# A change to a kernel

A Trainium2 kernel in raw Bass. Each change is traced through the code before it is run; then its result is given, and at the end why.

## The inputs

From the reference program:

~~~python
kernel_name = 'mk_perceiver_d1_seqx_r2_0cf77b'
~~~

The reference program's inputs, by name, type and shape:

~~~text
x: float32 [64, 32, 512]
ctx_1024: float32 [64, 257, 512]
L0_xattn_Wq: float32 [512, 512]
L0_xattn_Wk: float32 [512, 512]
L0_xattn_Wv: float32 [512, 512]
L0_xattn_Wo: float32 [512, 512]
L0_attn_Wq: float32 [2048, 512]
L0_attn_Wk: float32 [2048, 512]
L0_attn_Wv: float32 [2048, 512]
L0_attn_Wo: float32 [512, 2048]
L0_attn_lambda_q1: float32 [8, 128]
L0_attn_lambda_k1: float32 [8, 128]
L0_attn_lambda_q2: float32 [8, 128]
L0_attn_lambda_k2: float32 [8, 128]
L0_attn_rms_scale: float32 [256]
L0_ffn_gate_w: float32 [2, 512]
L0_ffn_w1: float32 [2, 512, 2048]
L0_ffn_b1: float32 [2, 2048]
L0_ffn_w2: float32 [2, 2048, 512]
L0_ffn_b2: float32 [2, 512]
L0_ffn_sw1: float32 [512, 2048]
L0_ffn_sb1: float32 [2048]
L0_ffn_sw2: float32 [2048, 512]
L0_ffn_sb2: float32 [512]
~~~

## The kernel

This version passes the check below. Parts that the changes do not touch are left out, as marked.

~~~python
from contextlib import ExitStack
import math
import concourse.bass as bass
from concourse import mybir
ALU = mybir.AluOpType
ACT = mybir.ActivationFunctionType
AX = mybir.AxisListType
F32 = mybir.dt.float32
F32R = mybir.dt.float32r
BF16 = mybir.dt.bfloat16
U32 = mybir.dt.uint32
P = 128
# ... lines 13 to 21 left out
GROUPS = TOKENS // GROUP
GT = GROUP // P
# ... lines 24 to 36 left out
CHUNKS_PER_EXPERT = HIDDEN // HC
# ... lines 38 to 593 left out
def block_c(nc, sb, pb, sem, io, x, ident, xt_hi, xt_lo):
# ... lines 595 to 725 left out
    def stages(eng, stage):
# ... lines 727 to 731 left out
        for g in range(1, GROUPS):
            stage(HEADS - 1, g, final=True)
    with nc.Block() as block:
# ... lines 735 to 745 left out
        def _(gp):
# ... lines 747 to 749 left out
            def stage(h, g, first=False, final=False):
# ... lines 751 to 753 left out
                if g == GROUPS - 1 and not final:
# ... lines 755 to 759 left out
        def _(act):
# ... lines 761 to 793 left out
            def stage(h, g, first=False, final=False):
# ... lines 795 to 805 left out
                if g == GROUPS - 1 and not final:
# ... lines 807 to 813 left out
                if g == GROUPS - 1 and not final:
# ... lines 815 to 821 left out
        def _(pe):
# ... lines 823 to 885 left out
            def stage(h, g, first=False, final=False):
# ... lines 887 to 911 left out
        def _(dve):
# ... lines 913 to 956 left out
            def stage(h, g, first=False, final=False):
# ... lines 958 to 1034 left out
def rotated(eng, outer, inner, stage):
# ... lines 1036 to 1041 left out
    for b in range(1, inner):
        stage(outer - 1, b, final=True)
def shared_ffn(nc, sb, pb, sem, name, x, xt_hi, xt_lo, b1_all, weights, io, k0, chunk0, chunks, extra):
# ... lines 1045 to 1050 left out
    o_added = sem(name + "_o_added")
    O_CREDIT = 2
    last = k0 > 0
    def beside(engine, eng, point, plain=True):
        if plain and engine in extra:
            extra[engine](eng, point, o_added, O_CREDIT)
    with nc.Block() as block:
# ... lines 1058 to 1068 left out
        def _(gp):
            def stage(c, g, first=False, final=False):
                for m in range(HT):
                    hid.pool_lo(gp, c * GROUPS + g, m, g % 2)
                beside("gpsimd", gp, g, first or final)
# ... lines 1074 to 1077 left out
        def _(act):
            def stage(c, g, first=False, final=False):
# ... lines 1080 to 1084 left out
                if g == GROUPS - 1 and not (final and last):
                    w1.split_hi(act, c + k0 + 1, shared=k0 > 0)
                beside("scalar", act, g, first or final)
# ... lines 1088 to 1091 left out
        def _(pe):
            def output(c, n, g):
# ... lines 1094 to 1096 left out
                for s in range(GT):
                    pe.wait_ge(o_added, GT * n + s + 1)
                    three_pass(pe, out_ps[s % 2][:, :], hid.terms(g % 2, s, w2)).then_inc(o_done, 1)
            def stage(c, g, first=False, final=False):
# ... lines 1101 to 1106 left out
                beside("tensor", pe, g, first or final)
# ... lines 1108 to 1113 left out
        def _(dve):
            def add(n, g):
                for s in range(GT):
                    dve.wait_ge(o_done, GT * n + s + 1)
                    dve.tensor_tensor(x[:, g * GT + s, :], out_ps[s % 2][:, :], x[:, g * GT + s, :], ALU.add).then_inc(o_added, 1)
                    beside("vector", dve, "step", chunks == 1)
            def stage(c, g, first=False, final=False):
# ... lines 1121 to 1132 left out
                if g == GROUPS - 1 and not (final and last):
# ... lines 1134 to 1136 left out
                beside("vector", dve, g, first or final)
            dve.sem_inc(o_added, O_CREDIT)
# ... lines 1139 to 1142 left out
def block_d(nc, sb, pb, sem, io, x, ident, xt_hi, xt_lo):
# ... lines 1144 to 1266 left out
    with ExitStack() as part:
# ... lines 1268 to 1296 left out
        def sync_beside(sp, point, o_added, credit):
            if point == "start":
# ... lines 1299 to 1307 left out
        def pool_beside(gp, point, o_added, credit):
            def load(g):
                gp.dma_start(rows_now[:, :, :], rows_v[:, g * GT:(g + 1) * GT, :]).then_inc(dispatch_loaded, 16)
            if point == "start":
                gp.memset(ones[:, :], 1.0).then_inc(slot_consts_loaded, 16)
                load(0)
            if point == 0:
# ... lines 1315 to 1317 left out
            if point in range(GROUPS):
                gp.wait_ge(dispatch_loaded, 16 * (point + 1))
                for s in range(GT):
                    t = point * GT + s
                    gp.indirect_dma_start(io["xn_slots"], bass.IndirectOffsetOnAxis(slots[:, t:t + 1], 0), rows_now[:, s, :], None)\
                        .then_inc(scattered, 16)
                if point + 1 < GROUPS:
                    gp.wait_ge(scattered, 16 * GT * (point + 1))
                    load(point + 1)
# ... lines 1327 to 1330 left out
            if point == "end":
                gp.wait_ge(w1.lo_ready, 2)
                w1.gather(gp, io["w1"], w_index[:, 0, 1:2])
        def scalar_beside(act, point, o_added, credit):
            if point == "start":
                act.wait_ge(score_step, 2)
                act.activation(gate_all[:, :, :], gate_all[:, :, :], ACT.Exp).then_inc(gate_exp, 1)
            if point == "end":
                act.wait_ge(idle_done, 2)
                act.activation(idle[1][:, :], idle_ps[1][:, :], ACT.Copy).then_inc(idle_read, 1)
        def tensor_beside(pe, point, o_added, credit):
            if point == 0:
# ... lines 1343 to 1346 left out
            if point == "end":
# ... lines 1348 to 1350 left out
        def vector_beside(dve, point, o_added, credit):
# ... lines 1352 to 1367 left out
            if point == "step":
                idle_sum(next(idle_tiles))
            own_step, own_base = own_start, 0
            if point == "start":
# ... lines 1372 to 1388 left out
            if point == 0:
# ... lines 1390 to 1400 left out
                chained(dve.tensor_copy(slots[:, :], slot_f[:, :]))
                dve.tensor_copy(free_slots[:, :], free_f[:, :])
                chained(dve.tensor_scalar(w_index_f[:, :, :], is_second[:, :, 0:1].broadcast_to([P, SLOT_GROUPS, CHUNKS_PER_EXPERT]),
                                          float(CHUNKS_PER_EXPERT * P), None, ALU.mult))
                chained(dve.tensor_tensor(w_index_f[:, :, :], w_index_f[:, :, :],
                                          w_base.unsqueeze(1).broadcast_to([P, SLOT_GROUPS, CHUNKS_PER_EXPERT]), ALU.add))
                dve.tensor_copy(w_index[:, :, :], w_index_f[:, :, :]).then_inc(slots_ready, 1)
                for g in range(SLOT_GROUPS):
                    ins = dve.tensor_scalar(b1_slots[:, g, :, :], b1_all[:, 0:CHUNKS_PER_EXPERT, :], is_second[:, g, 1:2],
                                            None, ALU.mult)
                chained(ins)
                for g in range(SLOT_GROUPS):
                    ins = dve.scalar_tensor_tensor(b1_slots[:, g, :, :], b1_all[:, CHUNKS_PER_EXPERT:2 * CHUNKS_PER_EXPERT, :],
                                                   is_second[:, g, 0:1], b1_slots[:, g, :, :], ALU.mult, ALU.add)
                chained(ins)
        own_start, own_slots = sem("own_start"), sem("own_slots")
        extra = {"sync": sync_beside, "gpsimd": pool_beside, "scalar": scalar_beside, "tensor": tensor_beside,
                 "vector": vector_beside}
        shared_ffn(nc, psb, ppb, sem, "s0", x, xt_hi, xt_lo, b1_all, weights, io, 0, SHARED0, 1, extra)
    with ExitStack() as part:
        def psb(name, shape, dt=F32):
            return part.enter_context(nc.sbuf_tensor(name, shape, dt))
        def ppb(name, shape, dt=F32):
            return part.enter_context(nc.psum_tensor(name, shape, dt))
        hid = Hidden("r", psb, ppb, sem)
        C = CHUNKS_PER_EXPERT
        STAGES = SLOT_GROUPS * C
        xs = psb("xs_hi", [P, KT, GROUP], F32R), psb("xs_lo", [P, KT, GROUP], F32R)
        b1_now = [psb(f"r_b1_now{i}", [P, HT]) for i in range(2)]
        index_now = [psb(f"index_now{i}", [P, 1], U32) for i in range(2)]
        expert_now = psb("expert_now", [P, 2])
        turned = ppb("r_turned", [P, KT, P])
        out_ps = [ppb(f"r_out_ps{i}", [P, D]) for i in range(GT)]
        turn_done = sem("r_turn_done")
        xs_hi_ready = sem("xs_hi_ready")
        xs_lo_ready = sem("xs_lo_ready")
        b1_ready = sem("r_b1_ready")
        index_ready = [sem(f"index_ready{i}") for i in range(2)]
        o_done = sem("r_o_done")
        o_read = sem("r_o_read")
        READ_CREDIT = GT
        idle_chain = sem("idle_chain")
        out_stored = sem("out_stored")
        gather_turn = sem("gather_turn")
        last_but_one = sem("last_but_one")
        with nc.Block() as block:
            @block.sync
            def _(sp):
                def store(g):
                    sp.wait_ge(idle_chain, g * 2 + 2)
                    sp.dma_start(out_slots_v[:, bass.ds(g * GT, GT), :], rows_now[:, :, :]).then_inc(out_stored, 16)
                def load(g):
                    sp.dma_start(rows_now[:, :, :], slots_v[:, bass.ds(g * GT, GT), :]).then_inc(rows_loaded, 16)
                sp.wait_ge(turn_done, GT)
                load(1)
                with sp.Fori(0, SLOT_GROUPS - 2) as g:
                    store(g)
                    sp.wait_ge(out_stored, g * 16 + 16)
                    load(g + 2)
                store(SLOT_GROUPS - 2)
                sp.wait_ge(w1.lo_ready, STAGES + 1)
                w1.load(sp, io["w1"], SHARED0 + 1)
                sp.wait_ge(w2.lo_ready, STAGES + 1)
                w2.load(sp, io["w2"], SHARED0 + 1)
                store(SLOT_GROUPS - 1)
                sp.wait_ge(out_stored, 16 * SLOT_GROUPS)
            @block.gpsimd
            def _(gp):
                def stage(g, c, first=False, final=False):
                    n = g * C + c
                    for m in range(HT):
                        hid.pool_lo(gp, n, m, c % 2)
                        if m == 1:
                            gp.wait_ge(index_ready[1], n + 1)
                            gp.sem_inc(gather_turn, 1)
                            w2.gather(gp, io["w2"], index_now[1][:, :])
                    if not (final and c >= C - 2):
                        gp.wait_ge(index_ready[0], n + 1)
                        gp.sem_inc(gather_turn, 1)
                        w1.gather(gp, io["w1"], index_now[0][:, :])
# ... lines 1481 to 1488 stand in the diff
                    n = g * C + c
                    for m in range(HT):
# ... lines 1491 to 1500 stand in the diff
            @block.tensor
            def _(pe):
                def turn(g, s, first=False):
                    if not first or s:
                        pe.wait_ge(xs_lo_ready, g * GT + s)
                    for k in range(KT):
                        mm = pe.transpose(turned[:, k, :], rows_now[:, s, k * P:(k + 1) * P], ident[:, :])
                    mm.then_inc(turn_done, 1)
                def output(n, g, c, turning=False, mark=False):
                    pe.wait_ge(w2.lo_ready, n + 2)
                    pe.wait_ge(hid.lo_ready, HT * n + HT)
                    if turning:
                        pe.wait_ge(rows_loaded, 16 * (g + 2))
                    for s in range(GT):
                        if turning:
                            turn(g + 1, s)
                        if c == 0:
                            pe.wait_ge(o_read, GT * g + s + 1)
                        mm = three_pass(pe, out_ps[s][:, :], hid.terms(c % 2, s, w2), start=c == 0, stop=c == C - 1)
                        if c == C - 1:
                            mm.then_inc(o_done, 1)
                    if mark:
                        mm.then_inc(last_but_one, 1)
                def stage(g, c, first=False, final=False):
                    n = g * C + c
                    pe.wait_ge(w1.lo_ready, n + 2)
                    if c == 0:
                        pe.wait_ge(xs_lo_ready, g * GT + GT)
                    for m in range(HT):
                        hid.product(pe, n, m, w1, lambda k: (xs[0][:, k, :], xs[1][:, k, :]), first)
                    if not first:
                        output(n - 1, g if c else g - 1, (c - 1) % C, turning=c == C - 1 and not final,
                               mark=c == C - 1 and final)
                pe.wait_ge(rows_loaded, 16)
                for s in range(GT):
                    turn(0, s, first=True)
                rotated(pe, SLOT_GROUPS, C, stage)
# ... lines 1538 to 1545 stand in the diff
                def biases(n, g, c):
                    dve.tensor_scalar(b1_now[c % 2][:, :], b1_slots[:, bass.ds(g, 1), c, :].rearrange("p a n -> p (a n)"), 1.0, None, ALU.mult)\
                        .then_inc(b1_ready, 1)
                def index(i, g, c):
                    dve.tensor_scalar(index_now[i][:, :], w_index[:, bass.ds(g, 1), c], 1.0, None, ALU.mult).then_inc(index_ready[i], 1)
                def evacuate(g):
                    dve.tensor_copy(expert_now[:, :], is_second[:, bass.ds(g, 1), :].rearrange("p a n -> p (a n)"))\
                        .then_inc(idle_chain, 1)
                    dve.wait_ge(idle_chain, g * 2 + 1)
                    for s in range(GT):
                        dve.wait_ge(o_done, g * GT + s + 1)
                        dve.scalar_tensor_tensor(rows_now[:, s, :], idle[1][:, :], expert_now[:, 1:2], out_ps[s][:, :],
                                                 ALU.mult, ALU.add).then_inc(o_read, 1)
                    dve.wait_ge(o_read, g * GT + GT + READ_CREDIT)
                    for s in range(GT):
                        ins = dve.scalar_tensor_tensor(rows_now[:, s, :], idle[0][:, :], expert_now[:, 0:1], rows_now[:, s, :],
                                                       ALU.mult, ALU.add)
                    ins.then_inc(idle_chain, 1)
                def stage(g, c, first=False, final=False):
                    n = g * C + c
                    dve.wait_ge(b1_ready, n + 1)
                    for m in range(HT):
                        hid.vector_relu(dve, n, m, b1_now[c % 2], first)
                        if m == 1:
                            if not first:
# ... lines 1571 to 1589 stand in the diff
                evacuate(SLOT_GROUPS - 1)
    routed_in = [rows_now, sb("routed_in", [P, GT, D])]
    fetched = [sem(f"fetched{i}") for i in range(2)]
    routed_added = sem("routed_added")
    stored = sem("stored")
    out_v = io["out"].rearrange("(t p) d -> p t d", p=P)
    rest = CHUNKS_PER_EXPERT - 1
    def sync_last(sp, point, o_added, credit):
        if point == "start":
            return
        for g in range(GROUPS):
            sp.wait_ge(routed_added, GT * (g + 1))
            sp.wait_ge(o_added, GT * (GROUPS * (rest - 1) + g + 1) + credit)
            sp.dma_start(out_v[:, g * GT:(g + 1) * GT, :], x[:, g * GT:(g + 1) * GT, :]).then_inc(stored, 16)
        sp.wait_ge(stored, 16 * GROUPS)
    def pool_last(gp, point, o_added, credit):
        groups = {"start": (0, 1), 1: (2,), 2: (3,)}.get(point, ())
        for g in groups:
            if g >= 2:
                gp.wait_ge(routed_added, GT * (g - 1))
            for s in range(GT):
                t = g * GT + s
# ... lines 1612 to 1624 stand in the diff
    import numpy as np
    p = np.arange(P)[:, None]
    token = np.arange(TILES)[None, :] * P + p
    least = np.broadcast_to(TOKENS - GROUP * np.arange(SLOT_GROUPS)[None, :], (P, SLOT_GROUPS))
    rows = np.arange(CHUNKS_PER_EXPERT)[None, :] * P + p
    return np.concatenate([token, SLOTS - 1 - token, least, rows], 1).astype(np.float32)
def build(nc, io):
    with ExitStack() as ctx:
        def sem(name):
            return ctx.enter_context(nc.semaphore(name))
        def cross_sem(name):
            cross_sems.append(nc.alloc_semaphore(name))
            return cross_sems[-1]
        cross_sems = []
        def scope():
            stack = ctx.enter_context(ExitStack())
            def sb(name, shape, dt=F32):
                return stack.enter_context(nc.sbuf_tensor(name, shape, dt))
            def pb(name, shape, dt=F32):
                return stack.enter_context(nc.psum_tensor(name, shape, dt))
            return stack, sb, pb
        _, sb, pb = scope()
        x = sb("x_res", [P, TILES, D])
        ident = sb("ident", [P, P])
        const_loaded = cross_sem("const_loaded")
        cross, csb, cpb = scope()
        cos_k, sin_k = csb("cos_k", [P, TK]), csb("sin_k", [P, TK])
        key_last, value_last = csb("key_last", [P, KT, BATCH]), csb("value_last", [P, KT, BATCH])
        ctx_raw = [csb(f"ctx_raw{i}", [P, KT, 2 * TKM]) for i in range(2)]
        ctx_loaded = [cross_sem(f"ctx_loaded{i}") for i in range(2)]
        weights = [(csb(n + "_hi", [P, KT, D], F32R), csb(n + "_lo", [P, KT, D], F32R)) for n in ("wk", "wv", "wo")]
        with nc.Block() as block:
            @block.sync
            def _(sp):
                sp.dma_start(ident[:, :], io["ident"]).then_inc(const_loaded, 16)
                sp.dma_start(cos_k[:, :], io["cos"]).then_inc(const_loaded, 16)
                sp.dma_start(sin_k[:, :], io["sin"]).then_inc(const_loaded, 16)
        stack, asb, apb = scope()
        block_a(nc, asb, apb, cross_sem, io, x, ident, cos_k, sin_k, key_last, value_last, weights, const_loaded,
                ctx_raw, ctx_loaded)
        stack.close()
        stack, bsb, bpb = scope()
        block_b(nc, bsb, bpb, cross_sem, io, x, ident, cos_k, sin_k, key_last, value_last, weights, ctx_raw, ctx_loaded)
        stack.close()
        cross.close()
        nc.clear_and_free_semaphores(cross_sems)
        nc.all_engine_barrier()
        _, sb, pb = scope()
        xt_hi, xt_lo = sb("x_t_hi", [P, KT, TOKENS], F32R), sb("x_t_lo", [P, KT, TOKENS], F32R)
        stack, csb, cpb = scope()
        block_c(nc, csb, cpb, sem, io, x, ident, xt_hi, xt_lo)
        stack.close()
        stack, dsb, dpb = scope()
        block_d(nc, dsb, dpb, sem, io, x, ident, xt_hi, xt_lo)
        stack.close()
def kernel(**inputs):
    import ml_dtypes
    import numpy as np
    import concourse.bacc as bacc
    from concourse.bass_utils import run_bass_kernel_spmd
    a = {n: np.asarray(v) for n, v in inputs.items()}
    half = X_HEAD // 2
    inv_freq = (1.0 / np.float32(10000.0) ** (np.arange(0, X_HEAD, 2, dtype=np.float32) / np.float32(X_HEAD))).astype(np.float32)
    angle = np.outer(np.arange(TK, dtype=np.float32), inv_freq).astype(np.float32).T
    cos, sin = np.cos(angle), np.sin(angle)
    wq, wk, wv = (a[f"L0_attn_{n}"].reshape(HEADS, 2, DH, KT, P) for n in ("Wq", "Wk", "Wv"))
    w_qk = np.concatenate([wq, wk], 1).transpose(0, 4, 3, 1, 2).reshape(HEADS, P, KT, 4 * DH)
    w_v = wv.transpose(0, 4, 3, 1, 2).reshape(HEADS, P, KT, 2 * DH)
    w_o = a["L0_attn_Wo"].reshape(D, HEADS, 2, DH).transpose(1, 3, 2, 0)
    w1 = np.concatenate([a["L0_ffn_w1"], a["L0_ffn_sw1"][None]]).reshape(EXPERTS, KT, P, CHUNKS_PER_EXPERT, HC)
    w2 = np.concatenate([a["L0_ffn_w2"], a["L0_ffn_sw2"][None]]).reshape(CHUNKS, HT, P, D)
    b1 = np.concatenate([a["L0_ffn_b1"], a["L0_ffn_sb1"][None]]).reshape(CHUNKS, HT, P)
    b2 = np.concatenate([a["L0_ffn_b2"], a["L0_ffn_sb2"][None]])
    same = np.arange(4)[:, None] == np.arange(P)[None, :] // TQ
    arrays = {
        "x": a["x"].reshape(TOKENS, D),
        "ctx_main": a["ctx_1024"][:, :TKM].reshape(BATCH * TKM, D).T,
        "ctx_last": a["ctx_1024"][:, TKM].T,
        "Wq": a["L0_xattn_Wq"].T, "Wk": a["L0_xattn_Wk"].T, "Wv": a["L0_xattn_Wv"].T, "Wo": a["L0_xattn_Wo"].T,
        "ident": np.eye(P, dtype=np.float32),
# ... lines 1705 to 1733 left out
~~~

## The check

Each version is built for the chip and then run in the instruction-level simulator with its race detector on. The run must end, and the outputs must be finite and agree with the reference within bounds. A version can fail by a data race, a semaphore race, a deadlock, NaN or inf, wrong values, a read of memory that it has not written, or a refusal by the build. The simulator fills memory that was never written with NaN and refuses most reads of bytes that still belong to an earlier tile.

## Change 1, to the kernel above

~~~diff
--- before.py
+++ after.py
@@ -1481,8 +1481,8 @@
                 rotated(gp, SLOT_GROUPS, C, stage)
             @block.scalar
             def _(act):
-                def slots_hi(g):
-                    for s in range(GT):
+                def slots_hi(g, tiles):
+                    for s in tiles:
                         act.wait_ge(turn_done, g * GT + s + 1)
                         act.activation(xs[0][:, :, s * P:(s + 1) * P], turned[:, :, :], ACT.Copy).then_inc(xs_hi_ready, 1)
                 def stage(g, c, first=False, final=False):
@@ -1491,10 +1491,13 @@
                         hid.scalar_hi(act, n, m, c % 2)
                         if m == 0 and not first:
                             w2.split_hi(act, n, shared=False)
+                    turning = c == C - 1 and not final
+                    if turning:
+                        slots_hi(g + 1, [0])
                     w1.split_hi(act, n + 2, shared=final and c == C - 1)
-                    if c == C - 1 and not final:
-                        slots_hi(g + 1)
-                slots_hi(0)
+                    if turning:
+                        slots_hi(g + 1, range(1, GT))
+                slots_hi(0, range(GT))
                 rotated(act, SLOT_GROUPS, C, stage)
                 act.wait_ge(last_but_one, 1)
                 w2.split_hi(act, STAGES, shared=False)
@@ -1538,8 +1541,8 @@
                 output(STAGES - 1, SLOT_GROUPS - 1, C - 1)
             @block.vector
             def _(dve):
-                def slots_lo(g):
-                    for s in range(GT):
+                def slots_lo(g, tiles):
+                    for s in tiles:
                         dve.wait_ge(xs_hi_ready, g * GT + s + 1)
                         dve.tensor_tensor(xs[1][:, :, s * P:(s + 1) * P], turned[:, :, :],
                                           f32(xs[0][:, :, s * P:(s + 1) * P]), ALU.subtract).then_inc(xs_lo_ready, 1)
@@ -1571,19 +1574,22 @@
                                 w2.split_lo(dve, n)
                                 dve.wait_ge(w2.lo_ready, n + 1)
                             index(1, g, c)
+                    turning = c == C - 1 and not final
+                    if turning:
+                        slots_lo(g + 1, [0])
                     w1.split_lo(dve, n + 2)
                     dve.wait_ge(w1.lo_ready, n + 3)
                     if not (final and c >= C - 2):
                         index(0, g + (c + 2) // C, (c + 2) % C)
                     if not (final and c == C - 1):
                         biases(n + 1, g + (c + 1) // C, (c + 1) % C)
-                    if c == C - 1 and not final:
-                        slots_lo(g + 1)
+                    if turning:
+                        slots_lo(g + 1, range(1, GT))
                     if c == 0 and not first:
                         evacuate(g - 1)
                 dve.sem_inc(o_read, READ_CREDIT)
                 biases(0, 0, 0)
-                slots_lo(0)
+                slots_lo(0, range(GT))
                 rotated(dve, SLOT_GROUPS, C, stage)
                 w2.split_lo(dve, STAGES)
                 dve.wait_ge(out_stored, 16 * (SLOT_GROUPS - 1))
@@ -1612,13 +1618,16 @@
                 gp.indirect_dma_start(routed_in[g % 2][:, s, :], None, io["out_slots"], bass.IndirectOffsetOnAxis(slots[:, t:t + 1], 0))\
                     .then_inc(fetched[g % 2], 16)
     def vector_last(dve, point, o_added, credit):
-        groups = {0: (0, 1), 1: (2,), 2: (3,)}.get(point, ())
+        groups = {1: (0, 1), 2: (2,), 3: (3,)}.get(point, ())
+        if groups:
+            dve.wait_ge(o_added, GT * (GROUPS * (rest - 1) + point) + credit)
         for g in groups:
             for s in range(GT):
                 if s == 0:
                     dve.wait_ge(fetched[g % 2], 16 * GT * (g // 2 + 1))
                 rows = x[:, g * GT + s, :]
                 dve.tensor_tensor(rows, routed_in[g % 2][:, s, :], rows, ALU.add).then_inc(routed_added, 1)
+            dve.wait_ge(routed_added, GT * (g + 1))
     shared_ffn(nc, sb, pb, sem, "s1", x, xt_hi, xt_lo, b1_all, weights, io, 1 + STAGES, SHARED0 + 1, rest,
                {"sync": sync_last, "gpsimd": pool_last, "vector": vector_last})
 def slot_constants():
~~~

### Trace

1. The diff in order.
   - Scalar: `slots_hi(g, tiles)` takes a tile list. In the turning stage tile 0 moves ahead of `w1.split_hi(act, n + 2)` and the rest stay behind it. It touches `turned` (PSUM), `xs[0]`, `turn_done`, `xs_hi_ready`.
   - Vector: `slots_lo(g, tiles)` gets the same split around `w1.split_lo`, `index(0,..)` and `biases`. It touches `turned`, `xs[1]`, `xs_lo_ready`.
   - Both initial calls become `range(GT)`.
   - `vector_last`: groups move from points 0, 1, 2 to 1, 2, 3. A wait on `o_added` comes before them and a wait on `routed_added` after each group. It touches `x` and `routed_in`.

2. Counts for the slot tiles. Before, the scalar queue waited `turn_done >= g*GT+s+1` for s = 0..GT-1 in order. Tile 0 followed by `range(1, GT)` gives the same sequence. First turning stage (g=0, c=C-1): values GT+1, then GT+2 to 2GT. A middle group g: (g+1)*GT+1 to (g+2)*GT. The last turning group is SLOT_GROUPS-2, ending at SLOT_GROUPS*GT. `final` suppresses the rest. `xs_hi_ready` and `xs_lo_ready` each still have one incrementing engine, one step per tile. No tile is skipped or doubled.

3. Does the early write of `xs[0][:, :, 0:P]` hit products of stage n = g*C+C-1 that still read it? On the tensor queue the HT calls `hid.product(...)` of stage n are issued before `output(n - 1, ..., turning=...)`, where `turn(g + 1, 0)` sits, and `mm.then_inc(turn_done, 1)` is on the transpose itself. The Trainium skill's page on TensorE states that matmuls start and complete in program order. So `turn_done` = (g+1)*GT+1 implies that all products of stage n have finished. Scalar's write waits on that count, and Vector's write of `xs[1]` waits on the `xs_hi_ready` that follows it. Closed.

4. Is `turned` overwritten early? `turn(g+1, 1)` waits `xs_lo_ready >= (g+1)*GT+1`, which only Vector's tile 0 subtract supplies. That subtract waited on Scalar's copy, so both readers are done. For s=0 the wait is (g+1)*GT, reached in the previous group. The two readers never overlap on the bank, since Vector waits for Scalar's increment. That order is unchanged.

5. Can the early wait close a cycle? Scalar now holds back `w1.split_hi(n+2)` until `turn(g+1,0)`. What that turn needs:
   - `w1.lo_ready >= n+2` comes from the split with argument n+1, in stage n-1.
   - `w2.lo_ready >= n+1` comes from `w2.split_lo(dve, n)` at m == 1 of the same Vector stage, fed by `w2.split_hi(act, n)` at m == 0. Both precede the new place.
   - `hid.lo_ready >= HT*n` comes from gpsimd stage n-1, whose gathers wait on `index_ready` up to n, given in Vector stage n-1.
   - `rows_loaded >= 16*(g+2)` is load(g+1). For g=0 it is `load(1)` after `turn_done >= GT`. For g>=1 it follows `store(g-1)`, which needs `idle_chain` = 2g from `evacuate(g-1)` in Vector stage (g,0), at least one stage earlier, since `rest` = C-1 is at least 1.
   
   None of these needs the w1 split of stage n.

6. The other direction: the w1 split needs the w1 terms that PE releases. Its waits are in the class body, left out. The products of stage n are before the turn, so a release after them is already given. After tile 0, PE may block at `turn(g+1,1)` only until Vector's early subtract, which depends on Scalar's early copy and not on the split. It may then block at turn s=2, if GT > 2, until both engines pass their split and reach `range(1, GT)`. The raw w1 for this split was requested by the gpsimd gather of stage n-1. No arc returns to PE. In the final group `turning` is false and the old order stands.

7. `index(0, ..)` still follows `dve.wait_ge(w1.lo_ready, n + 3)`, and `biases` was already ahead of all `slots_lo`. `xs` readiness for stage (g+1, 0) is the full (g+1)*GT+GT as before.

8. `vector_last` points. `beside("vector", dve, g, first or final)` runs them only in peeled stages: point 0 in the first, and by `for b in range(1, inner): stage(outer - 1, b, final=True)` points 1, 2, 3 in the last chunk. So every group is handled once, all now in chunk rest-1.

9. Is the new `o_added` wait reachable on the queue that itself increments it? At point p, n = GROUPS*(rest-1)+p and the wait is GT*n + 2. The start gives 2 by `dve.sem_inc(o_added, O_CREDIT)`, and each `add` gives GT. The value is met once `add(n-1, ..)` has been issued. The call of `add` inside `stage` is in left-out lines, ahead of `beside`, which ends the stage. The two-deep `hid.terms(g % 2, ...)` and the `first` flag fit a lag of exactly one. The printed lines do not settle this fully. A longer lag would hang, but nothing printed suggests it.

10. Hazards on `x`. Point 1 updates rows of group 0, just written by `add(n-1, 0)`. The Trainium skill's VectorE page warns that back-to-back Vector operations do not make read-after-write safe, and the `o_added` wait covers this. Group 1's earlier add was counted in the same total. Then `add(.., 1)` in stage 2 reads rows that `vector_last` wrote, and `dve.wait_ge(routed_added, GT * (g + 1))` covers it: 2*GT after group 1, 3*GT, 4*GT. All values equal what has been issued.

11. Fetch loop. Start fetches groups 0 and 1. The gpsimd queue at point 1 waits `routed_added >= GT` after its own `pool_lo` calls. Vector reaches point 1 needing output n-1, whose low terms are older, and `pool_lo` calls of the same stage, which are ahead of that wait. Group 2 is then fetched into `routed_in[0]`, whose readers have finished. Vector's point 2 waits `fetched[0] >= 32*GT`. gpsimd point 2 waits 2*GT, already given at Vector's point 1. Vector's point 3 waits `fetched[1] >= 32*GT`. Vector's add in stage 2 needs gpsimd's `pool_lo` of stage 1, ahead of its wait. No cycle.

12. `sync_last` waits for both `routed_added >= GT*(g+1)` and the last add of group g before storing, so moving the routed add later cannot expose partial rows.

13. Weighing: the riskiest new access is the early copy into `xs[0]` tile 0. It is closed by `turn_done` on a transpose issued behind the products. The residual doubt is the hidden position of `add` in step 9 and the hidden waits in the splits. The forecast is a pass.

Verdict before the run: it passes the check (chance of passing: 86 in 100).

### Result

The version passed the check.

## Why change 1 passed

A near version failed with a data race:

~~~text
RaceCondition: Single-core race (core 0)
READ(x_res) without proper synchronization with prior op WRITE(x_res) which is DVE instruction #2910, but this READ is only synchronized with DVE instructions through #2909.
Prior Instruction I-9612 : DVE TensorTensor wait:S[s1_o_done]>=35 out=[dt.float32@x_res_set+1024:[[8192, 128], [1, 512]]] in=[dt.float32@s1_out_ps0_set:[[512, 128], [1, 512]], dt.float32@x_res_set+1024:[[8192, 128], [1, 512]]] op=AluOpType.add  update:S[s1_o_added]++1
[cut]
~~~

From that version to this one:

~~~diff
--- before.py
+++ after.py
@@ -1620,4 +1620,6 @@
     def vector_last(dve, point, o_added, credit):
         groups = {1: (0, 1), 2: (2,), 3: (3,)}.get(point, ())
+        if groups:
+            dve.wait_ge(o_added, GT * (GROUPS * (rest - 1) + point) + credit)
         for g in groups:
             for s in range(GT):
@@ -1626,4 +1628,5 @@
                 rows = x[:, g * GT + s, :]
                 dve.tensor_tensor(rows, routed_in[g % 2][:, s, :], rows, ALU.add).then_inc(routed_added, 1)
+            dve.wait_ge(routed_added, GT * (g + 1))
     shared_ffn(nc, sb, pb, sem, "s1", x, xt_hi, xt_lo, b1_all, weights, io, 1 + STAGES, SHARED0 + 1, rest,
                {"sync": sync_last, "gpsimd": pool_last, "vector": vector_last})
~~~

The weakest place is the read of `x` in `vector_last` straight after the shared add to the same rows on the same engine. The near version lacked both waits and raced there. Its message names the earlier write: a DVE add waiting `s1_o_done>=35`, output at `x_res` offset 1024. With rows of 512 that is tile 2. From `GT * n + s + 1` with GT = 4, n = 8 and s = 2, group 0 of the last chunk.

The reading instruction is cut; it is likely `vector_last` at point 1, s = 2. Tiles 0 and 1 were covered indirectly, because PE's output for s = 3 waits on an `o_added` value that, with credit 2, implies their adds. Nothing covered tile 2.

The added wait at point 1 is `GT * (8 + 1) + 2` = 38: all 36 adds plus the credit. Points 2 and 3 give 42 and 46.

The second added wait, `routed_added >= GT * (g + 1)`, covers the reverse order: group 1's rows are updated at point 1, then read by `add` for n = 9. A version with only one wait is not run.

The rule comes from the message and from the Trainium skill's VectorE page: program order with DRAIN does not make a same-engine read-after-write safe. The tile 0 split keeps its counts and stays behind `turn_done`.

On a chip. No chip run of this version is shown, and a pass in the simulator leaves that open.

The trace in hindsight. Step 10 decided it: it found the back-to-back Vector accesses to `x` and closed both directions with the two new waits. Step 13 ranked the `xs[0]` copy as riskiest, while the near run shows the `x` read was the exposed one; step 10 had closed it already. Step 9 left open where `add` sits inside `stage`, and step 6 the waits inside the splits; both rested on left-out lines. The pass shows that neither hangs in the simulator, and the message's n = 8 fits the lag of one. Step 8 relied on the partly hidden `rotated` for point 0.

To carry over. When a Vector update is moved next to another Vector update of the same SBUF rows, check for a completion wait in each direction, with the count recomputed including any credit and covering every tile, since a producer handshake may cover only the earlier ones.
